# A change to a kernel

A Trainium2 kernel in raw Bass. Each change is traced through the code before it is run; then its result is given, and at the end why.

## The inputs

The reference program's inputs, by name, type and shape:

~~~text
x: float32 [3125, 128]
src: int32 [103125]
dst: int32 [103125]
edge_attr_10: float32 [103125, 10]
edge_attr_4: float32 [103125, 4]
edge_weight: float32 [103125]
node_vec1: float32 [3125, 1]
L0_gnn_W_neigh1: float32 [128, 128]
L0_gnn_b_neigh1: float32 [128]
L0_gnn_W_self1: float32 [128, 128]
L0_gnn_b_self1: float32 [128]
L0_gnn_W_neigh2: float32 [128, 128]
L0_gnn_b_neigh2: float32 [128]
L0_gnn_W_self2: float32 [128, 128]
L0_gnn_b_self2: float32 [128]
L1_gnn_W1: float32 [128, 128]
L1_gnn_b1: float32 [128]
L1_gnn_W2: float32 [128, 64]
L1_gnn_b2: float32 [64]
L1_gnn_W3: float32 [64, 128]
L1_gnn_b3: float32 [128]
L1_gnn_W4: float32 [128, 128]
L1_gnn_b4: float32 [128]
L2_gnn_W_fc1: float32 [10, 100]
L2_gnn_W_fc2: float32 [100, 128]
L2_gnn_W_sc0: float32 [32, 32]
L2_gnn_W_sc1: float32 [32, 32]
L2_gnn_W_l1_0: float32 [32, 32]
L2_gnn_W_l1_1: float32 [32, 32]
L2_gnn_W_l2_0: float32 [64, 32]
L2_gnn_W_l2_1: float32 [64, 32]
L2_gnn_W_alpha: float32 [64, 1]
L3_gnn_ip_w1: float32 [128, 256]
L3_gnn_ip_b1: float32 [256]
L3_gnn_ip_ln_w: float32 [256]
L3_gnn_ip_ln_b: float32 [256]
L3_gnn_ip_w2: float32 [256, 128]
L3_gnn_ip_b2: float32 [128]
L3_gnn_pn_w: float32 [128]
L3_gnn_pn_b: float32 [128]
L3_gnn_ta_w1: float32 [1, 128]
L3_gnn_ta_b1: float32 [128]
L3_gnn_ta_ln_w: float32 [128]
L3_gnn_ta_ln_b: float32 [128]
L3_gnn_ta_w2: float32 [128, 128]
L3_gnn_ta_b2: float32 [128]
L3_gnn_g1_w: float32 [128, 128]
L3_gnn_g1_att_src: float32 [4, 32]
L3_gnn_g1_att_dst: float32 [4, 32]
L3_gnn_g1_ew: float32 [128, 128]
L3_gnn_g1_att_edge: float32 [4, 32]
L3_gnn_g1_b: float32 [128]
L3_gnn_g2_w: float32 [128, 128]
L3_gnn_g2_att_src: float32 [4, 32]
L3_gnn_g2_att_dst: float32 [4, 32]
L3_gnn_g2_ew: float32 [128, 128]
L3_gnn_g2_att_edge: float32 [4, 32]
L3_gnn_g2_b: float32 [128]
L3_gnn_n1_w: float32 [128]
L3_gnn_n1_b: float32 [128]
L3_gnn_n2_w: float32 [128]
L3_gnn_n2_b: float32 [128]
~~~

## The kernel

This version passes the check below. Parts that the changes do not touch are left out, as marked.

~~~python
from contextlib import ExitStack
import numpy as np
import concourse.bass as bass
from concourse import mybir
F32 = mybir.dt.float32
I32 = mybir.dt.int32
BF16 = mybir.dt.bfloat16
F16 = mybir.dt.float16
F8 = mybir.dt.float8e4
U8 = mybir.dt.uint8
ALU = mybir.AluOpType
ACT = mybir.ActivationFunctionType
AX = mybir.AxisListType.X
P = 128
# ... lines 15 to 17 left out
MUL = 32
HEADS = 4
C = D // HEADS
BUCKETS = -(-N // P)
NP = BUCKETS * P
TILES = -(-E // P)
EP = TILES * P
RUN = TILES
ITEMS = TILES + BUCKETS - 1
RING = 16
TURNS = -(-ITEMS // RING)
ITEMS_RUN = TURNS * RING
IBLK = -(-ITEMS_RUN // P)
IPAD = IBLK * P
ZR = 13
ZTURNS = RUN // ZR
assert ZTURNS * ZR == RUN
ZLOOK = 42
ZCOLS = ZLOOK * ZR
ZTILES = TILES - ZCOLS
ZQUADS = ZTILES // 4
assert ZQUADS * 4 == ZTILES
# ... lines 40 to 47 stand in the diff
CHUNKS = [(c, min(c + 512, NP)) for c in range(0, NP, 512)]
SLOT = 3232
MID = NP // 2
GROUP = 4
# ... lines 52 to 59 left out
assert EA_SPLITS * SPLIT * P == 10 * EW and TW_SPLITS * SPLIT * P == 3 * EW
assert EW >= EP
# ... lines 62 to 66 left out
assert CBLOCKS * CDIGITS >= BUCKETS
# ... lines 68 to 73 left out
WEIGHTS = ["wn1", "ws1", "wn2", "ws2", "gcn0", "gcn1", "gcn2", "gcn3", "wy", "wsc", "wl2a", "wl2b",
           "walpha", "wfc2", "ipw1a", "ipw1b", "ipw2a", "ipw2b", "taw2", "gw0", "gw1", "ident"]
VECS = ["bn1", "bs1", "bn2", "bs2", "gb0", "gb1", "gb2", "gb3", "ipb1a", "ipb1b", "lnwa", "lnwb", "lnba",
        "lnbb", "ipb2", "pnw", "pnb", "tab2", "g1b", "g2b", "n1w", "n1b", "n2w", "n2b"]
def gnn_kernel(nc, io, out):
    with ExitStack() as ctx:
# ... lines 80 to 82 left out
        def S(name):
            if name not in sems:
                sems[name] = ctx.enter_context(nc.semaphore(name))
            return sems[name]
        def dram(name, shape, dt=F32):
            return nc.dram_tensor(name, shape, dt).ap()
        ps = ctx.enter_context(nc.psum_tensor("ps", [P, 8 * 512], F32))
        acc = ps[:, 0:NP]
        side = ps[:, 7 * 512:8 * 512]
# ... lines 92 to 95 left out
        ident = w["ident"]
# ... lines 97 to 104 left out
        mem = sb("mem", [P, 7 * SLOT + 20 * RUN])
        big = mem[:, 0:7 * SLOT]
        G = [big[:, i * SLOT:i * SLOT + NP] for i in range(7)]
        edge = mem[:, 7 * SLOT:7 * SLOT + 20 * RUN]
        fillw = edge[:, 0:8 * RUN]
        ae = edge[:, 8 * RUN:16 * RUN]
        z = edge[:, 16 * RUN:20 * RUN]
        dloc = sb("dloc", [P, IPAD])
        srcI = sb("srcI", [P, IPAD], I32)
        src_scan = sb("src_scan", [P, RUN], I32)
        keep = sb("keep", [P, RUN])
        still = sb("still", [P, RUN])
        bk_row = sb("bk_row", [1, ITEMS_RUN], I32)
        quad_row = sb("quad_row", [1, ITEMS_RUN // GROUP], I32)
        rings = sb("rings", [P, 2 * RING * P])
        rows = rings[:, 0:RING * P]
        hot = rings[:, RING * P:2 * RING * P]
        idx_ring = sb("idx_ring", [P, RING], I32)
        node = sb("node", [P, 24 * BUCKETS])
        def nd(i, k=1):
            return node[:, i * BUCKETS:(i + k) * BUCKETS]
        nodeid, cnt, rowptr, nextptr, deg, invdeg, has, dinv = (nd(i) for i in range(8))
        a8, aeloop8 = nd(8, 8), nd(16, 8)
# ... lines 128 to 134 stand in the diff
        root, rstd = spread[:, 0:BUCKETS], spread[:, BUCKETS:2 * BUCKETS]
        var_ps = ps[:, 8 * 512 - BUCKETS:8 * 512]
        over = gat[:, 0:BUCKETS + 1]
        quad_tile = gat[0:1, 4 * BUCKETS:4 * BUCKETS + ITEMS_RUN // GROUP].bitcast(I32)
        quad_word = gat[0:1, 4 * BUCKETS + ITEMS_RUN // GROUP:4 * BUCKETS + 2 * (ITEMS_RUN // GROUP)].bitcast(I32)
        first_tiles = rings[0:1, 2 * IPAD - ITEMS_RUN:2 * IPAD].bitcast(I32)
        acc1 = ps[:, P:NP + P]
        flag = sb("flag", [1, 1], I32)
        item_f, thresh = rows[:, 0:8 * IBLK], rows[:, P:P + BUCKETS]
        item_i = sb("item_i", [P, 2 * IBLK], I32)
        thresh_i = sb("thresh_i", [P, BUCKETS - 1], I32)
        keepT = sb("keepT", [8, 2 * P])
        carry = hot[0:8, 0:P + 1]
        carry_in = sb("carry_in", [P, 8])
        rp_d = dram("rp_d", [NP + P])
        item_d = dram("item_d", [2, IPAD], I32)
        alt_tab = dram("alt_tab", [NP, D])
        nodevec_d = dram("nodevec_d", [2, NP])
        tabs = [dram(f"tab{i}", [NP, RW if i else D]) for i in range(3)]
        rows_d = dram("rows_d", [P, (FRONT + ITEMS_RUN + GROUP) * D])
# ... lines 155 to 161 stand in the diff
        tw16_d = dram("tw16_d", [9, EW], BF16)
        hid_w_d = dram("hid_w_d", [3, 10, 100], BF16)
        tw1_w_d = dram("tw1_w_d", [3, 3, P], BF16)
        ae_d = dram("ae_d", [EW, 8])
        def cut(a, k):
            return a.rearrange("p (a b) -> p a b", b=k)
        deg_bc, xT, attr_bc = G[0], G[1], G[5]
        tile_row = G[2][0:1, 0:IPAD].bitcast(I32)
        parts16 = [mem[:, 4 * SLOT + i * CSPLIT:4 * SLOT + (i + 1) * CSPLIT].bitcast(BF16) for i in range(3)]
        rest = rings[:, 0:NP]
        rest_narrow = cut(rings[:, 0:BUCKETS * H2], H2)
        high_narrow, middle_narrow = (cut(parts16[0], P)[:, :, i * H2:(i + 1) * H2] for i in range(2))
        low_narrow = cut(parts16[2], P)[:, :, 0:H2]
        fold = mem[:, 7 * SLOT + 20 * RUN - COUNTS - P:7 * SLOT + 20 * RUN - COUNTS]
        assert 4 * SLOT + 3 * CSPLIT <= 7 * SLOT + 20 * RUN - COUNTS - P
        counts = mem[:, 7 * SLOT + 20 * RUN - COUNTS:7 * SLOT + 20 * RUN].bitcast(F8) \
            .rearrange("p (s d) -> p s d", s=BUCKETS)
        assert 4 * SLOT + 3 * CSPLIT <= 7 * SLOT + 20 * RUN - COUNTS
        src_hot = mem[:, 2 * SLOT:2 * SLOT + CRING * CW // 2].bitcast(BF16)
        dst_hot = hot[:, 0:CRING * P // 2].bitcast(BF16)
        packed = [mem[:, 2 * SLOT + CRING * CW // 2 + i * CW:2 * SLOT + CRING * CW // 2 + (i + 1) * CW].bitcast(I32)
                  for i in range(2)]
        times16_at = 2 * SLOT + CRING * CW // 2 + 2 * CW
        times16 = mem[:, times16_at:times16_at + CW].bitcast(I32)
# ... lines 186 to 191 left out
        at_col = 5 * SLOT - 4 * IPAD - CW // 2
        node_iota16 = mem[:, at_col:at_col + CW // 2].bitcast(F16)
        src_f, src_col, src_weight, src_tmp = (mem[:, at_col + CW // 2 + i * IPAD:at_col + CW // 2 + (i + 1) * IPAD]
                                               for i in range(4))
        assert times16_at + CW + CDIGITS * CW // 4 <= at_col
        tw_ring = G[3][0:27, 2 * TW_COLS:3 * TW_COLS].bitcast(BF16)
        split_at = 4 * SLOT + 3 * CSPLIT + 160
# ... lines 199 to 202 left out
        assert split_at + 2 * SPLIT + 3 * SPLIT // 2 <= 7 * SLOT + 20 * RUN - COUNTS - P
        tw_act, tw_th = (G[2][:, IPAD + i * 2 * TW_COLS:IPAD + (i + 1) * 2 * TW_COLS] for i in range(2))
        ae_ring = G[2][:, IPAD + 4 * TW_COLS:IPAD + 4 * TW_COLS + RING * 8]
        taln_kept = G[5][:, CSPLIT:CSPLIT + D]
# ... lines 207 to 213 stand in the diff
        sums_from_1 = mem[:, 7 * SLOT - 256:7 * SLOT + 2 * NP]
        alphaT, convT = edge[:, 0:NP], edge[:, NP:2 * NP]
        sh_rows = edge[:, 0:IBLK * 512]
        shT = edge[:, 3 * NP:3 * NP + 4 * IPAD]
        after = 3 * NP + 4 * IPAD
        msg_ring = edge[:, after:after + 2 * GROUP * 256]
        mul_tmp = edge[:, after + 2 * GROUP * 256:after + 2 * GROUP * 256 + GROUP * 192]
        assert after + 2 * GROUP * 256 + GROUP * 192 <= 20 * RUN
        slot6 = 6 * SLOT + RING * P
        hid_ring = big[0:100, slot6:slot6 + 2 * GROUP * P]
        w_ring = G[3][:, 0:2 * GROUP * P]
        dot_sum = big[:, slot6 + 2 * GROUP * P:slot6 + 2 * GROUP * P + GROUP * MUL]
        pT = edge[:, 0:4 * IPAD]
        zhot = big[:, SLOT:SLOT + ZR * P].bitcast(BF16)
        zhotT = big[:, SLOT + ZR * P:SLOT + 2 * ZR * P].bitcast(BF16)
        zwork = big[:, SLOT + 2 * ZR * P:3 * SLOT]
        zprod, zmask = zwork[:, 0:ZR * 4 * BUCKETS], zwork[:, 1300:1300 + ZR * BUCKETS]
        zsum, zrest = zwork[:, 1632:1632 + 4 * ZR], zwork[:, 1700:1800]
        ztab = zwork[:, 1800:1950].bitcast(BF16)
        ident16, iota16 = zwork[:, 1952:2016].bitcast(BF16), zwork[:, 2016:2080].bitcast(F16)
        src_low, src_high = G[6][:, 0:ZCOLS], G[6][:, RUN:RUN + ZCOLS]
        src_look = src_scan[:, 0:ZCOLS]
        src_tiles = srcI[:, 0:TQUADS * 4]
        tile_at = 6 * SLOT + 2 * RUN
        tile_ring = [mem[:, a:a + GROUP * RW].rearrange("p (t f) -> p t f", f=RW)
                     for a in (tile_at, tile_at + GROUP * RW, tile_at + 2 * GROUP * RW, 3 * SLOT - GROUP * RW)]
        assert tile_at + 3 * GROUP * RW <= 7 * SLOT
        assert SLOT + 2 * ZR * P + 2080 <= 3 * SLOT - GROUP * RW
        edgew = G[6][:, 3 * ITEMS_RUN:3 * ITEMS_RUN + 4 * D]
        z_v, run_v = (a.rearrange("p (j h) -> p j h", h=4) for a in (z, run))
        fill_v, ae_v = (a.rearrange("p (j h) -> p j h", h=8) for a in (fillw, ae))
# ... lines 245 to 296 left out
        def _(sp):
            def load(dst, src, sem="loads"):
                sp.dma_start(dst, src).then_inc(S(sem), 16)
# ... lines 300 to 316 left out
            sp.dma_start(rp_d[NP:NP + P].rearrange("(p b) -> p b", p=P), small[:, 0:1]).then_inc(S("node_out"), 16)
# ... lines 318 to 350 left out
            def store_table(i):
                sp.wait_ge(S("table_rows"), i)
                sp.dma_start(tabs[i - 1].rearrange("(b p) f -> p b f", p=P),
                             G[4].rearrange("p (b f) -> p b f", f=D)).then_inc(S("table_out"), 16)
# ... lines 355 to 378 left out
            load(deg_bc, nodevec_d[0:1, :].to_broadcast([P, NP]), "nodevec_in")
            load(attr_bc, io["attr"].to_broadcast([P, NP]), "nodevec_in")
            store_table(1)
            load(tile_row, item_d[1:2, :], "item_in")
# ... lines 383 to 386 left out
            def feature_step(i, g):
                def features(u, n, at):
                    sp.dma_start(ea_ring[:, u * P:(u + n) * P], ea16_d[:, bass.ds(at, n * P)].unsqueeze(1)
                                 .to_broadcast([30, 3, n * P])).then_inc(S(f"load_in{g}"), 16)
# ... lines 391 to 401 left out
            def edge_turn(i, last=False):
                for g in range(QUADS):
# ... lines 404 to 408 left out
                    sp.dma_start(tw_ring[:, g % 2 * TW_COLS:(g % 2 + 1) * TW_COLS],
                                 tw16_d[:, bass.ds(i * (QUADS * TW_COLS) + g * TW_COLS, TW_COLS)].unsqueeze(1)
                                 .to_broadcast([9, 3, TW_COLS])).then_inc(S(f"tw_in{g % 2}"), 16)
# ... lines 412 to 423 left out
            store_terms(TURNS - 1, STEPS + 3)
            sp.wait_ge(S("ae_out"), 16 * (TURNS + 1))
# ... lines 426 to 431 stand in the diff
                             a8.rearrange("p (b h) -> p b h", h=8)[:, :, 0:4]).then_inc(S("table_out"), 16)
                sp.wait_ge(S("table_rows"), 2 + g)
                sp.dma_start(tabs[1 + g].rearrange("(b p) f -> p b f", p=P)[:, :, 0:D],
                             G[4].rearrange("p (b f) -> p b f", f=D)).then_inc(S("table_out"), 16)
# ... lines 436 to 443 left out
            for g in range(2):
# ... lines 445 to 457 left out
                with sp.Fori(-(-ZQUADS // 4), TQUADS // 4) as i:
# ... lines 459 to 461 left out
                for q in range(TQUADS // 4 * 4, TQUADS):
# ... lines 463 to 470 left out
        def _(pool):
# ... lines 472 to 479 left out
            def gather(dst, table, index, sem):
                pool.indirect_dma_start(dst, None, table, bass.IndirectOffsetOnAxis(index, 0)).then_inc(S(sem), 16)
# ... lines 482 to 490 left out
            def split(x, parts):
# ... lines 492 to 496 left out
                then(pool.tensor_tensor(x, x, parts[0], ALU.subtract))
                then(pool.tensor_copy(parts[1], x))
                then(pool.tensor_tensor(parts[2], x, parts[1], ALU.subtract))
# ... lines 500 to 513 left out
            def node_gather(dst, table, sem, width):
                for b in range(BUCKETS):
                    gather(dst[:, b * width:(b + 1) * width], table, end_i[:, b:b + 1], sem)
# ... lines 517 to 526 left out
            for c in range(IBLK):
                gather(sh_rows[:, c * 512:(c + 1) * 512], io["ea4_rows"], item_i[:, IBLK + c:IBLK + c + 1], "sh_rows")
            pool.wait_ge(S("table_out"), 16)
# ... lines 530 to 536 left out
            def gather_tiles(g, a, b):
                for t in range(a, b):
                    slot, q = t // GROUP % 4, t // GROUP
                    if t % GROUP == 0 and (q >= 4 or g):
                        pool.wait_ge(S(f"tile_out{slot}"), tiles_out(g, slot, q // 4))
                        if q >= 4:
                            pool.wait_ge(S(f"terms_out{slot}"), terms_out(g, slot, min(q - 4, (ZQUADS - 1 - slot) // 4 * 4)))
                    gather(tile_ring[slot][:, t % GROUP, :], tabs[1 + g], src_tiles[:, t:t + 1], f"row_in{slot}")
            pool.wait_ge(S("scan_loads"), 64)
# ... lines 546 to 575 stand in the diff
                for a, b in CHUNKS:
                    for k, (wt, x) in enumerate(pairs):
                        last = pe.matmul(ps[:, a:b], wt, x[:, a:b], start=(k == 0), stop=(k == len(pairs) - 1))
                last.then_inc(S(sem), 1)
            def turn(x, sem):
                for b in range(BUCKETS):
                    last = pe.transpose(ps[:, b * P:(b + 1) * P], x[:, b * P:(b + 1) * P], ident)
                last.then_inc(S(sem), 1)
            def item_turn(x, sem):
                for c in range(IBLK):
                    xc = x[:, c * 512:(c + 1) * 512].rearrange("p (e h) -> p h e", h=4)
                    for h in range(4):
                        k = 4 * c + h
                        last = pe.transpose(ps[:, k * P:(k + 1) * P], xc[:, h, :], ident)
                last.then_inc(S(sem), 1)
            def norm(xs, n):
# ... lines 592 to 604 left out
                for a, b in CHUNKS:
                    for j in range(a // P, b // P):
                        last = pe.matmul(ps[:, j * P:(j + 1) * P], rstd[:, j:j + 1].to_broadcast([P, P]), ident, start=True,
                                         stop=True, skip_group_check=True)
                    last.then_inc(S("norm_scale"), 1)
            def small_turn(n, k):
                pe.wait_ge(S("scan_last"), n)
# ... lines 612 to 617 stand in the diff
                                     skip_group_check=True)
                return last
            def gather_pass(n):
                clear()
                with pe.Fori(0, TURNS) as i:
                    for u in range(RING):
# ... lines 624 to 627 left out
                        pe.matmul(ps[:, bass.ds(b * P, P)], rows[:, u * P:(u + 1) * P], hot[:, u * P:(u + 1) * P],
                                  start=False, stop=False, skip_group_check=True).then_inc(S("alt_item_done"), 1)
            def weighted_pass(m):
                clear()
                with pe.Fori(0, TURNS) as i:
                    for g in range(QUADS):
                        one_bucket = pe.value_load(quad_row[0:1, bass.ds(i * QUADS + g, 1)], min_val=0, max_val=BUCKETS)
                        def product(place, u):
                            return pe.matmul(ps[:, bass.ds(place, P)], hot[:, u * P:(u + 1) * P],
# ... lines 637 to 703 left out
            pe.transpose(side[0:8, 0:P], small[:, 32:40], ident).then_inc(S("setup_ps"), 1)
            pe.matmul(ps[:, 0:2], ones[:, 0:P], small[:, 16:18], start=True, stop=True).then_inc(S("setup_ps"), 1)
            pe.wait_ge(S("tw_prep"), 1)
            pe.matmul(ps[:, 8:11], ones[:, 0:P], small[:, 22:25], start=True, stop=True).then_inc(S("setup_ps"), 1)
            pe.wait_ge(S("tw_prep"), 2)
            pe.transpose(ps[0:3, 128:256], small[:, 29:32], ident).then_inc(S("setup_ps"), 1)
# ... lines 710 to 881 left out
            def find_sources(g):
                before = ZLOOK * g
                if g == 0:
                    pe.sem_inc(S("zhot_ps"), 2)
                    pe.sem_inc(S("z_ps"), 2)
                z_steps(pe, [(lambda i, k, s: z_transposes(i, k, s, before), 0),
                             (lambda i, k, s: z_products(i, k, s, before), 1)], 1)
# ... lines 889 to 892 left out
            small_turn(1, 8)
# ... lines 894 to 899 left out
            for g in range(2):
# ... lines 901 to 903 left out
                for b in range(BUCKETS):
                    last = pe.matmul(side[:, b * 8:(b + 1) * 8], G[1][:, b * P:(b + 1) * P], att[:, 8 * g:8 * g + 8],
                                     start=True, stop=True, skip_group_check=True)
                last.then_inc(S("a8_ps"), 1)
                turn(G[1], "rowsT")
# ... lines 909 to 917 stand in the diff
                pe.wait_ge(S("columns"), g + 2)
                weighted_pass(g)
# ... lines 920 to 925 left out
            for c, (a, b) in enumerate(CHUNKS):
                pe.wait_ge(S("layer_done"), 3 + c + 1)
                for k in range(a, b, P):
                    last = pe.transpose(ps[:, k:k + P], G[0][:, k:k + P], ident)
                last.then_inc(S("outT"), 1)
        @block.scalar
        def _(act):
# ... lines 933 to 940 left out
            def rows_out(n):
                act.wait_ge(S("rowsT"), n)
                if n > 1:
                    act.wait_ge(S("table_out"), 16 + 32 * (n - 2))
# ... lines 945 to 951 left out
            def unpack(b):
                column = counts[:, :, b * P:(b + 1) * P]
                below = small[:, 1:2]
# ... lines 955 to 976 left out
            def high(n, a, b, done):
                act.wait_ge(S("y"), done)
                if n in NARROW:
                    nc.scalar.copy(high_narrow[:, a // P:b // P, :],
                                   cut(G[2][:, a:b], P)[:, :, 0:H2]).then_inc(S("high_part"), 1)
# ... lines 982 to 1030 left out
            def copy_w(i, k, g):
                hold(act, S("w_ps"), k + 3)
                hold(act, S("msg"), k + 1)
                for j in range(GROUP):
                    src = ps[:, 512 + j * P:512 + (j + 1) * P]
                    dst = w_ring[:, ((g % 2) * GROUP + j) * P:((g % 2) * GROUP + j + 1) * P]
                    nc.scalar.activation(dst[:, 0:2 * MUL], src[:, 0:2 * MUL], ACT.Copy,
                                         scale=shT[:, bass.ds(k * (4 * GROUP) + 4 * j, 1)])
                a, b = (cut(t, P)[:, :, 2 * MUL:P] for t in (w_ring[:, (g % 2) * 512:(g % 2 + 1) * 512],
# ... lines 1040 to 1056 left out
            act.wait_ge(S("run8"), 1)
            act.dma_start(seg_d.rearrange("(p j) h -> p (j h)", p=P), fillw).then_inc(S("seg_zeroed"), 16)
# ... lines 1059 to 1062 left out
            act.wait_ge(S("run8"), 2)
            act.dma_start(run8_d.rearrange("(p j) h -> p (j h)", p=P), fillw).then_inc(S("run8_out"), 16)
            norm([(G[0], G[2]), (G[1], G[3])], 4)
            norm([(G[0], G[2])], 5)
            for g in range(2):
# ... lines 1068 to 1071 left out
                    act.sem_inc(S("zhotT"), 2)
                def copy_hot(i, k, s):
                    act.wait_ge(S("zhot_ps"), k + (ZLOOK * g + 3))
# ... lines 1075 to 1080 stand in the diff
                act.wait_ge(S("z_out"), 16 * (g + 1))
# ... lines 1082 to 1100 stand in the diff
                    k = i * QUADS + q
                    one_bucket = act.value_load(quad_row[0:1, bass.ds(k, 1)], min_val=0, max_val=BUCKETS)
                    with act.If(one_bucket > 0):
# ... lines 1104 to 1116 left out
                with act.Fori(0, TQUADS // 4) as i:
                    for q in range(QUADS):
                        load_rows(i, q, lambda slot: i * 16 + tiles_out(g, slot, 1 if slot <= q else 0))
# ... lines 1120 to 1125 stand in the diff
            norm([(G[0], G[2])], 8)
            act.wait_ge(S("table_out"), 16 + 32 * 2)
            for c, (a, b) in enumerate(CHUNKS):
# ... lines 1129 to 1131 left out
        def _(dve):
            vec = nc.vector
            count = [0]
            def link(ins):
                count[0] += 1
                ins.then_inc(S("dve_link"), 1)
                dve.wait_ge(S("dve_link"), count[0])
            def wide(a, k):
                return a.unsqueeze(2).to_broadcast([P, a.shape[1], k])
            vec.memset(zeros[:], 0.0)
            vec.memset(small[:, 1:2], -7.5 / CBASE)
            vec.memset(ones[:, 0:P], 1.0 / P)
# ... lines 1144 to 1149 stand in the diff
            link(vec.tensor_tensor(keep[:], prev, cur, ALU.is_equal))
            link(vec.tensor_tensor_scan(still[:], keep[:], keep[:], 1.0, ALU.mult, ALU.mult))
            vec.tensor_copy(small[:, 32:40], still[:, RUN - 1:RUN].to_broadcast([P, 8])).then_inc(S("setup"), 1)
            dve.wait_ge(S("setup_ps"), 1)
            link(vec.tensor_copy(keepT[:, 0:P], side[0:8, 0:P]))
            link(vec.tensor_scalar(keepT[:, P:2 * P], keepT[:, 0:P], 1.0, BIG, ALU.subtract, ALU.mult))
            dve.wait_ge(S("iotas"), 3)
            for b in range(BUCKETS):
                link(vec.tensor_scalar(hot[:, 0:RUN], first, nodeid[:, b:b + 1], None, ALU.is_lt, ALU.add,
                                       accum_out=cnt[:, b:b + 1]))
            link(vec.tensor_scalar(cnt, cnt, 1.0, 0.0, ALU.subtract, ALU.max))
            vec.tensor_copy(rowsel, cnt).then_inc(S("setup"), 1)
            dve.wait_ge(S("setup_ps"), 2)
            w1b1, lnw = small[:, 20:22], small[:, 18:19]
            link(vec.tensor_tensor(w1b1, small[:, 16:18], ps[:, 0:2], ALU.subtract))
            vec.tensor_tensor(small[:, 22:24], w1b1, w1b1[:, 0:1].to_broadcast([P, 2]), ALU.mult)
            vec.tensor_tensor(small[:, 24:25], w1b1[:, 1:2], w1b1[:, 1:2], ALU.mult).then_inc(S("tw_prep"), 1)
            dve.wait_ge(S("setup_ps"), 3)
            link(vec.tensor_copy(small[:, 25:28], ps[:, 8:11]))
            link(vec.tensor_scalar(small[:, 28:29], small[:, 26:27], 2.0, None, ALU.mult))
            vec.tensor_tensor(small[:, 29:31], w1b1, lnw.to_broadcast([P, 2]), ALU.mult)
            vec.tensor_copy(small[:, 31:32], small[:, 19:20]).then_inc(S("tw_prep"), 1)
# ... lines 1172 to 1176 left out
            vec.tensor_reduce(attw[:], cut(edgew[:, 0:2 * D], C), AX, ALU.add).then_inc(S("tw_prep"), 1)
            link(vec.tensor_scalar(t_var, t_time, small[:, 25:26], small[:, 28:29], ALU.mult, ALU.add))
            link(vec.tensor_tensor(t_var, t_var, t_time, ALU.mult))
            vec.tensor_scalar(t_var, t_var, small[:, 27:28], 0.0, ALU.add, ALU.max).then_inc(S("tw_prep"), 1)
            dve.wait_ge(S("tw_std"), 1)
            vec.memset(t_one, 1.0)
            link(vec.reciprocal(t_var, t_var))
            vec.tensor_tensor(t_time, t_time, t_var, ALU.mult).then_inc(S("tw_prep"), 1)
            dve.wait_ge(S("ptr_rows"), 16 * BUCKETS)
            link(vec.tensor_copy(G[3], G[2].bitcast(I32)))
            link(vec.tensor_tensor(cut(G[3], P), cut(G[3], P), wide(nodeid, P), ALU.is_lt))
            link(vec.tensor_reduce(deg, cut(G[3], P), AX, ALU.add))
            vec.scalar_tensor_tensor(rowptr, cnt, float(P), deg, ALU.mult, ALU.add).then_inc(S("setup"), 1)
            dve.wait_ge(S("setup"), 3)
            dve.wait_ge(S("rp_in"), 32)
            vec.tensor_tensor(deg, nextptr, rowptr, ALU.subtract).then_inc(S("setup"), 1)
            dve.wait_ge(S("setup"), 4)
            link(vec.tensor_scalar(invdeg, deg, 1.0, None, ALU.max))
            link(vec.reciprocal(invdeg, invdeg))
            link(vec.tensor_scalar(has, deg, 1.0, None, ALU.min))
            link(vec.tensor_scalar(cnt, nextptr, 1.0, 0.0, ALU.subtract, ALU.max))
            link(vec.tensor_copy(end_i, cnt))
            link(vec.tensor_scalar(cnt, has, 1.0, -FAR, ALU.subtract, ALU.mult))
# ... lines 1200 to 1202 left out
            vec.reciprocal(dinv, dinv).then_inc(S("setup"), 1)
# ... lines 1204 to 1231 left out
            vec.tensor_tensor(cut(G[3][:, 0:IPAD], P), cut(G[3][:, 0:IPAD], P), wide(item_off, P),
                              ALU.subtract).then_inc(S("setup"), 1)
# ... lines 1234 to 1238 left out
            vec.tensor_copy(srcI[:], ps[:, 1024:1024 + IPAD]).then_inc(S("setup"), 1)
# ... lines 1240 to 1249 left out
            with dve.Fori(0, TURNS) as i:
                for u in range(RING):
# ... lines 1252 to 1255 left out
                    vec.tensor_scalar(dst_hot[:, c * P:(c + 1) * P], node_iota16[:, 0:P],
                                      dloc[:, bass.ds(i * RING + u, 1)], src_weight[:, bass.ds(i * RING + u, 1)],
                                      ALU.is_equal, ALU.mult).then_inc(S("count_ready"), 1)
# ... lines 1259 to 1261 left out
            vec.tensor_scalar(flag[:], side[0:1, 0:1], (E - LOST) / P, None, ALU.is_lt).then_inc(S("flag"), 1)
            alt = alt_flag(dve)
            def item_columns(dst, n):
                vec.tensor_copy(dst.rearrange("p (c k h) -> p c h k", c=IBLK, h=4),
                                ps[:, 0:4 * IPAD].rearrange("p (c h k) -> p c h k", c=IBLK, h=4)).then_inc(S("columns"), 1)
# ... lines 1267 to 1291 left out
            def sum_rows(n):
# ... lines 1293 to 1300 left out
                with dve.Else():
                    dve.wait_ge(S("high_part"), pass_done(n))
                    if n in NARROW:
                        vec.tensor_tensor(rest_narrow, cut(G[2], P)[:, :, 0:H2], high_narrow,
                                          ALU.subtract).then_inc(S("rest"), 1)
                        dve.wait_ge(S("middle_part"), n + 1)
                        vec.tensor_tensor(low_narrow, rest_narrow, middle_narrow, ALU.subtract).then_inc(S("low_part"), 1)
                    else:
                        vec.tensor_tensor(rest, G[2], parts16[0], ALU.subtract).then_inc(S("rest"), 1)
                        dve.wait_ge(S("middle_part"), n + 1)
                        vec.tensor_tensor(parts16[2], rest, parts16[1], ALU.subtract).then_inc(S("low_part"), 1)
# ... lines 1312 to 1334 left out
            def norm(xs, n, ready=None):
# ... lines 1336 to 1341 left out
                vec.reciprocal(rstd, root).then_inc(S("norm_rstd"), 1)
# ... lines 1343 to 1436 left out
            def add_together(k, g, one_bucket):
                dve.wait_ge(S("sums_ps"), k + 3)
                dve.wait_ge(S("summed"), k * GROUP + 2 * GROUP)
                dst, o = sums_from_1[:, bass.ds(one_bucket * 256, 256)], sums_at(g, 0)
                vec.tensor_tensor(dst, dst, ps[:, o:o + 256], ALU.add).then_inc(S("summed"), GROUP)
            def add_tile(k, g, j, bucket_from_1):
                dst, o = sums_from_1[:, bass.ds(bucket_from_1 * 256, 256)], sums_at(g, j)
                dve.wait_ge(S("sums_ps"), k + 3)
                dve.wait_ge(S("summed"), k * GROUP + (j + 2 * GROUP))
                vec.tensor_tensor(dst, dst, ps[:, o:o + 256], ALU.add).then_inc(S("summed"), 1)
# ... lines 1447 to 1497 left out
            scans = [0]
            def across(dst, k, penal, op0, op1, init):
                scans[0] += 1
                n = scans[0]
                link(vec.memset(carry[:, 0:1], init))
                vec.tensor_copy(small[:, 32:32 + k], dst[:, RUN - 1, 0:k]).then_inc(S("scan_last"), 1)
                dve.wait_ge(S("scan_lastT"), n)
                vec.tensor_tensor_scan(carry[0:k, 1:P + 1], keepT[0:k, (P if penal else 0):(2 * P if penal else P)],
                                       side[0:k, 0:P], init, op0, op1).then_inc(S("scan_carry"), 1)
                dve.wait_ge(S("scan_carryT"), n)
                link(vec.tensor_copy(carry_in[:, 0:k], side[:, 256:256 + k]))
                for h in range(k):
# ... lines 1510 to 1515 stand in the diff
                dve.wait_ge(S("ae_in"), 16)
                for h in range(8):
                    last = vec.tensor_tensor_scan(fill_v[:, :, h], keep[:], ae_v[:, :, h], 0.0, ALU.mult, ALU.add)
                link(last)
                across(fill_v, 8, False, ALU.mult, ALU.add, 0.0).then_inc(S("run8"), 1)
            def zhots(i, k, s, g):
                dve.wait_ge(S("zhot_ps"), k + (ZLOOK * g + 1))
                for j in range(ZR):
                    last = vec.tensor_scalar(zhot[:, (s * ZR + j) * P:(s * ZR + j + 1) * P], iota16,
                                             src_low[:, bass.ds(k * ZR + j, 1)], None, ALU.is_equal)
                last.then_inc(S("zhot"), 1)
            def select(i, k, s, g):
                n = k + ZLOOK * g
                vec.tensor_tensor(cut(zmask, BUCKETS), iota[:, 0:BUCKETS].unsqueeze(1).to_broadcast([P, ZR, BUCKETS]),
                                  wide(src_high[:, bass.ds(k * ZR, ZR)], BUCKETS),
                                  ALU.is_equal).then_inc(S("zmask"), 1)
                dve.wait_ge(S("z_ps"), n + 3)
                dve.wait_ge(S("zmask"), n + 1)
                for a in range(0, ZR, 5):
                    b = min(a + 5, ZR)
                    last = vec.tensor_tensor(cut(zprod[:, a * 100:b * 100], 4), cut(z_candidates(a, b), 4),
                                             wide(zmask[:, a * BUCKETS:b * BUCKETS], 4), ALU.mult)
# ... lines 1538 to 1540 left out
                vec.tensor_reduce(cut(zsum, 4), zprod.rearrange("p (j s h) -> p j h s", j=ZR, h=4), AX,
# ... lines 1542 to 1544 left out
            def find_sources(g, asrc):
                dve.wait_ge(S("table_rows"), 2 + g)
                link(vec.tensor_scalar(src_low.bitcast(I32), src_look, 7, None, ALU.arith_shift_right))
                link(vec.tensor_copy(src_high, src_low.bitcast(I32)))
                link(vec.tensor_copy(src_low, src_look))
                link(vec.scalar_tensor_tensor(src_low, src_high, -float(P), src_low, ALU.mult, ALU.add))
                rest_v = cut(zrest, 4)
                parts = [ztab[:, i * 100:(i + 1) * 100] for i in range(3)]
                link(vec.tensor_copy(cut(parts[0], 4), asrc))
                link(vec.tensor_tensor(rest_v, asrc, cut(parts[0], 4), ALU.subtract))
                link(vec.tensor_copy(parts[1], zrest))
                link(vec.tensor_tensor(parts[2], zrest, parts[1], ALU.subtract))
                link(vec.tensor_copy(ident16, ident))
                link(vec.tensor_copy(iota16, iota[:]))
                if g == 0:
                    dve.sem_inc(S("z_masked"), 1)
                    dve.sem_inc(S("z_taken"), 1)
                z_steps(dve, [(lambda i, k, s: zhots(i, k, s, g), 0), (lambda i, k, s: select(i, k, s, g), 2)], 2)
                dve.wait_ge(S("z_taken"), ZLOOK * (g + 1) + 1)
# ... lines 1564 to 1573 left out
            for g in range(2):
                a8v, loop8 = cut(a8, 8), cut(aeloop8, 8)
                asrc, adst, aloop = a8v[:, :, 0:4], a8v[:, :, 4:8], loop8[:, :, 4 * g:4 * g + 4]
# ... lines 1577 to 1633 stand in the diff
                dve.wait_ge(S("gatT"), g + 1)
                link(vec.scalar_tensor_tensor(G[0], acc, v[f"g{g + 1}b"], G[0], ALU.add, ALU.add))
                vec.tensor_scalar(G[0], G[0], 10.0, -10.0, ALU.min, ALU.max).then_inc(S("norm_in"), 1)
# ... lines 1637 to 1641 left out
                if g == 0:
                    vec.tensor_scalar(G[0], G[0], 1.0, None, ALU.subtract).then_inc(S("gat_in"), 1)
                    dve.wait_ge(S("gat_in"), 2)
            vec.scalar_tensor_tensor(G[0], G[0], 1.0, G[3], ALU.subtract, ALU.add).then_inc(S("norm_in"), 1)
            norm([(G[0], G[2])], 8, "layer_done")
def layouts(x):
# ... lines 1648 to 1651 left out
    dst = np.full(EP + 1, NP, np.int32)
    dst[0] = -1
    dst[1:E + 1] = x["dst"]
    src = pad(x["src"], EP)
# ... lines 1656 to 1668 left out
    for c in range(3):
        at, to = (wl2a, 2 * MUL + MUL * c) if c < 2 else (wl2b, 0)
        at[np.ix_(to + u, mixed[c])] = wl1[:MUL]
# ... lines 1672 to 1718 left out
def kernel(**inputs):
# ... lines 1720 to 1723 left out
    io = {k: nc.dram_tensor(f"in_{k}", a.shape, mybir.dt.from_np(a.dtype), kind="ExternalInput").ap()
# ... lines 1725 to 1729 left out
~~~

## The check

Each version is built for the chip and then run in the instruction-level simulator with its race detector on. The run must end, and the outputs must be finite and agree with the reference within bounds. A version can fail by a data race, a semaphore race, a deadlock, NaN or inf, wrong values, a read of memory that it has not written, or a refusal by the build. The simulator fills memory that was never written with NaN and refuses most reads of bytes that still belong to an earlier tile.

## Change 1, to the kernel above

~~~diff
--- before.py
+++ after.py
@@ -40,8 +40,7 @@
 TQUADS = -(-TILES // 4)
 FRONT = 32
 RW = D + HEADS
-ZMAX_AT = (316, 292)
-SEG_AFTER, PROB_AFTER, SSEG_AFTER = 8, 60, 60
+PROB_AT = 312
 BIG = 1e30
 FAR = float(1 << 20)
 LN_EPS = 1e-5
@@ -128,7 +127,7 @@
         nodei = sb("nodei", [P, 3 * BUCKETS], I32)
         rowsel, end_i, start_i = (nodei[:, i * BUCKETS:(i + 1) * BUCKETS] for i in range(3))
         gat = sb("gat", [P, 24 * BUCKETS])
-        zmax, sseg, ploop, rs = (gat[:, 4 * i * BUCKETS:4 * (i + 1) * BUCKETS] for i in range(4))
+        seg8, (ploop, rs) = gat[:, 0:8 * BUCKETS], (gat[:, 4 * i * BUCKETS:4 * (i + 1) * BUCKETS] for i in (2, 3))
         am = gat[:, 16 * BUCKETS:24 * BUCKETS]
         small = sb("small", [P, 48])
         spread = rings[:, 2 * RING * P - 2 * BUCKETS:2 * RING * P]
@@ -155,7 +154,6 @@
         z_d = dram("z_d", [EP, 4])
         seg_d = dram("seg_d", [EP, 8])
         run8_d = dram("run8_d", [EP, 8])
-        run4_d = [dram(f"run4_{i}", [EP, 4]) for i in range(4)]
         p_d = [dram(f"p_{i}", [EP, 4]) for i in range(2)]
         tw_d = dram("tw_d", [3, EW])
         ea16_d = dram("ea16_d", [30, EW], BF16)
@@ -207,7 +205,8 @@
         tw1_ps, tw2_ps = ps[:, 2 * 512:3 * 512], ps[:, 3 * 512:4 * 512]
         run = big[:, 5 * SLOT:5 * SLOT + 4 * RUN]
         pen_keep = big[:, 6 * SLOT:6 * SLOT + RUN]
-        pen_still = big[:, 6 * SLOT + RUN:6 * SLOT + 2 * RUN]
+        pen_next = big[:, 6 * SLOT + 1:6 * SLOT + 1 + RUN]
+        pen_still, pen_until = (big[:, 7000 + i * RUN:7000 + (i + 1) * RUN] for i in range(2))
         prob_rows = big[:, SLOT:SLOT + IBLK * 512]
         ea_ring = big[0:90, 6 * SLOT:6 * SLOT + RING * P // 2].bitcast(BF16)
         sums, scT = edge[:, 0:2 * NP], edge[:, 2 * NP:3 * NP]
@@ -426,6 +425,8 @@
             sp.wait_ge(S("layer_done"), 3)
             load(ae, ae_d[0:EP].rearrange("(p j) h -> p (j h)", p=P), "ae_in")
             load(src_tiles, io["src_tiles"], "scan_loads")
+            load(small[0:P - 1, 40:42].bitcast(I32), io["dst_ext"][RUN:P * RUN].rearrange("(p j) -> p j", j=RUN)[:, 0:2],
+                 "ends_in")
             def store_gat(g):
                 sp.wait_ge(S("a8"), g + 1)
                 sp.dma_start(tabs[1 + g].rearrange("(b p) f -> p b f", p=P)[:, :, D:RW],
@@ -546,30 +547,21 @@
             pool.wait_ge(S("run8_out"), 16)
             node_gather(aeloop8, run8_d, "aeloop_rows", 8)
             for g in range(2):
-                pool.wait_ge(S("table_out"), 16 + 32 * (g + 1))
-                at = ZMAX_AT[g]
-                gather_tiles(g, 0, at)
-                pool.wait_ge(S("runmax_out"), 16 * (g + 1))
-                node_gather(zmax, run4_d[2 * g], "zmax_rows", 4)
-                gather_tiles(g, at, at + SEG_AFTER)
-                at += SEG_AFTER
                 pool.wait_ge(S("am"), 2 * g + 1)
                 pool.wait_ge(S("seg_zeroed"), 16)
                 for b in range(BUCKETS):
                     pool.indirect_dma_start(
                         seg_d, bass.IndirectOffsetOnAxis(start_i[:, b:b + 1], 0), am[:, b * 8:(b + 1) * 8], None,
                         bounds_check=EP - 1, oob_is_err=False).then_inc(S("seg_out"), 16)
-                gather_tiles(g, at, at + PROB_AFTER)
-                at += PROB_AFTER
+                pool.wait_ge(S("table_out"), 16 + 32 * (g + 1))
+                gather_tiles(g, 0, PROB_AT)
                 pool.wait_ge(S("p_out"), 16 * (g + 1))
                 for c in range(IBLK):
                     gather(prob_rows[:, c * 512:(c + 1) * 512], p_d[g].rearrange("(t e) h -> t (e h)", e=P),
                            item_i[:, IBLK + c:IBLK + c + 1], "prob_rows")
-                gather_tiles(g, at, at + SSEG_AFTER)
-                at += SSEG_AFTER
-                pool.wait_ge(S("runsum_out"), 16 * (g + 1))
-                node_gather(sseg, run4_d[2 * g + 1], "sseg_rows", 4)
-                gather_tiles(g, at, TQUADS * GROUP)
+                gather_tiles(g, PROB_AT, TQUADS * GROUP)
+                pool.wait_ge(S("run8_out"), 16 * (g + 2))
+                node_gather(seg8, run8_d, "seg_rows", 8)
         @block.tensor
         def _(pe):
             def dense(pairs, sem):
@@ -612,6 +604,13 @@
                 pe.transpose(side[0:k, 0:P], small[:, 32:32 + k], ident).then_inc(S("scan_lastT"), 1)
                 pe.wait_ge(S("scan_carry"), n)
                 pe.transpose(side[:, 256:256 + k], carry[0:k, 0:P], ident[0:k, 0:k]).then_inc(S("scan_carryT"), 1)
+            def small_turn_back(n):
+                pe.wait_ge(S("scan_last"), n)
+                for i in range(2):
+                    last = pe.transpose(side[0:4, i * P:(i + 1) * P], small[:, 32 + 4 * i:36 + 4 * i], ident)
+                last.then_inc(S("scan_lastT"), 1)
+                pe.wait_ge(S("scan_carry"), n)
+                pe.transpose(side[:, 256:260], carry[0:4, 1:P + 1], ident[0:4, 0:4]).then_inc(S("scan_carryT"), 1)
             def clear():
                 for k in range(BUCKETS + 1):
                     last = pe.matmul(ps[:, k * P:(k + 1) * P], zeros[:], zeros[:], start=True, stop=False,
@@ -909,9 +908,10 @@
                 pe.wait_ge(S("a8"), g + 1)
                 pe.wait_ge(S("table_rows"), 2 + g)
                 find_sources(g)
-                small_turn(2 + 3 * g, 4)
-                small_turn(3 + 3 * g, 8)
-                small_turn(4 + 3 * g, 4)
+                small_turn(2 + 4 * g, 8)
+                small_turn(3 + 4 * g, 4)
+                small_turn_back(4 + 4 * g)
+                small_turn(5 + 4 * g, 4)
                 pe.wait_ge(S("prob_rows"), 16 * IBLK * (g + 1))
                 pe.wait_ge(S("table_rows"), 2 + g)
                 item_turn(prob_rows, "columns_ps")
@@ -1075,6 +1075,9 @@
                     act.wait_ge(S("z_ps"), k + (ZLOOK * g + 1))
                     nc.scalar.copy(zhotT[:, s * ZR * P:(s + 1) * ZR * P], zhot_ps[s]).then_inc(S("zhotT"), 1)
                 z_steps(act, [(copy_hot, 0)], 0)
+                act.wait_ge(S("seg_out"), 16 * BUCKETS * (g + 1))
+                act.wait_ge(S("run8_out"), 16 * (g + 1))
+                act.dma_start(fillw, seg_d.rearrange("(p j) h -> p (j h)", p=P)).then_inc(S("fill_in"), 16)
                 act.wait_ge(S("z_taken"), ZLOOK * (g + 1) + 1)
                 act.dma_start(z_d[ZTILES * P:EP].rearrange("(p j) h -> p (j h)", p=P),
                               z[:, 0:ZCOLS * 4]).then_inc(S("z_out"), 16)
@@ -1082,19 +1085,12 @@
                 for slot in range(4):
                     act.wait_ge(S(f"terms_out{slot}"), 16 * (g + 1) * ((ZQUADS - slot + 3) // 4))
                 act.dma_start(z, z_d.rearrange("(p j) h -> p (j h)", p=P)).then_inc(S("scan_in"), 16)
-                act.wait_ge(S("runmax"), g + 1)
-                act.dma_start(run4_d[2 * g].rearrange("(p j) h -> p (j h)", p=P), run).then_inc(S("runmax_out"), 16)
-                act.wait_ge(S("am"), 2 * g + 2)
-                nc.scalar.activation(ploop, ploop, ACT.Exp).then_inc(S("ploop"), 1)
-                act.wait_ge(S("seg_out"), 16 * BUCKETS * (g + 1))
-                act.wait_ge(S("run8_out"), 16)
-                act.dma_start(fillw, seg_d.rearrange("(p j) h -> p (j h)", p=P)).then_inc(S("scan_in"), 16)
                 act.wait_ge(S("alpha"), g + 1)
                 nc.scalar.activation(z, z, ACT.Exp).then_inc(S("prob"), 1)
                 act.wait_ge(S("prob"), g + 1)
                 act.dma_start(p_d[g].rearrange("(p j) h -> p (j h)", p=P), z).then_inc(S("p_out"), 16)
-                act.wait_ge(S("runsum"), g + 1)
-                act.dma_start(run4_d[2 * g + 1].rearrange("(p j) h -> p (j h)", p=P), run).then_inc(S("runsum_out"), 16)
+                act.wait_ge(S("run8"), 3 + g)
+                act.dma_start(run8_d.rearrange("(p j) h -> p (j h)", p=P), fillw).then_inc(S("run8_out"), 16)
                 def load_rows(i, q, tiles_done):
                     for slot in range(4):
                         hold(act, S(f"tile_out{slot}"), tiles_done(slot))
@@ -1120,6 +1116,8 @@
                 for i in range(TQUADS // 4, TURNS):
                     for q in range(QUADS):
                         load_rows(i, q, lambda slot: tiles_out(g, slot, (min(i * QUADS + q, TQUADS - 1) - slot) // 4 + 1))
+                act.wait_ge(S("am"), 2 * g + 2)
+                nc.scalar.activation(ploop, ploop, ACT.Exp).then_inc(S("ploop"), 1)
                 norm([(G[0], G[2])], 6 + g)
                 act.wait_ge(S("elu_min"), g + 1)
                 nc.scalar.activation(G[2], G[2], ACT.Exp).then_inc(S("elu_exp"), 1)
@@ -1144,6 +1142,7 @@
             vec.memset(ones[:, P:2 * P], 0.5 / P)
             vec.memset(eps[:], LN_EPS)
             link(vec.memset(small[:, 0:1], float(E)))
+            link(vec.memset(small[:, 40:42], 0.0))
             dve.wait_ge(S("scan_loads"), 48)
             link(vec.tensor_copy(big[:, SLOT:SLOT + 3 * RUN], big[:, 0:3 * RUN].bitcast(I32)))
             prev, cur, first = (big[:, SLOT + i * RUN:SLOT + (i + 1) * RUN] for i in range(3))
@@ -1510,6 +1509,21 @@
                     last = vec.scalar_tensor_tensor(dst[:, :, h], pen_still if penal else still[:],
                                                     carry_in[:, h:h + 1], dst[:, :, h], op0, op1)
                 return last
+            def across_back(dst):
+                scans[0] += 1
+                n = scans[0]
+                link(vec.memset(carry[:, P:P + 1], -BIG))
+                link(vec.tensor_copy(small[:, 36:40], pen_until[:, 0:1].to_broadcast([P, 4])))
+                vec.tensor_copy(small[:, 32:36], dst[:, 0, 0:4]).then_inc(S("scan_last"), 1)
+                dve.wait_ge(S("scan_lastT"), n)
+                vec.tensor_tensor_scan(carry[0:4, 0:P][:, ::-1], side[0:4, P:2 * P][:, ::-1], side[0:4, 0:P][:, ::-1],
+                                       -BIG, ALU.add, ALU.max).then_inc(S("scan_carry"), 1)
+                dve.wait_ge(S("scan_carryT"), n)
+                link(vec.tensor_copy(carry_in[:, 0:4], side[:, 256:260]))
+                for h in range(4):
+                    last = vec.scalar_tensor_tensor(dst[:, :, h], pen_until, carry_in[:, h:h + 1], dst[:, :, h],
+                                                    ALU.add, ALU.max)
+                return last
             def run_ae():
                 vec.memset(fillw, 0.0).then_inc(S("run8"), 1)
                 dve.wait_ge(S("seg_zeroed"), 16)
@@ -1577,57 +1591,68 @@
                 dve.wait_ge(S("a8_ps"), g + 1)
                 vec.tensor_copy(a8, side[:, 0:8 * BUCKETS]).then_inc(S("a8"), 1)
                 dve.wait_ge(S("a8"), g + 1)
-                find_sources(g, asrc)
-                dve.wait_ge(S("scan_in"), 32 * g + 16)
-                link(vec.tensor_tensor(z_v, z_v, ae_v[:, :, 4 * g:4 * g + 4], ALU.add))
-                link(vec.tensor_scalar(pen_keep, keep[:], 1.0, BIG, ALU.subtract, ALU.mult))
-                link(vec.tensor_scalar(pen_still, still[:], 1.0, BIG, ALU.subtract, ALU.mult))
-                for h in range(4):
-                    last = vec.tensor_tensor_scan(run_v[:, :, h], pen_keep, z_v[:, :, h], -BIG, ALU.add, ALU.max)
-                link(last)
-                across(run_v, 4, True, ALU.add, ALU.max, -BIG).then_inc(S("runmax"), 1)
-                zm, pl, sg, amv = cut(zmax, 4), cut(ploop, 4), cut(sseg, 4), cut(am, 8)
-                link(vec.tensor_scalar(cnt, has, 1.0, BIG, ALU.subtract, ALU.mult))
+                pl, amv, seg = cut(ploop, 4), cut(am, 8), cut(seg8, 8)
+                sg, zm = seg[:, :, 0:4], seg[:, :, 4:8]
                 if g == 0:
                     dve.wait_ge(S("aeloop_rows"), 16 * BUCKETS)
                     link(vec.tensor_tensor(cut(aeloop8, 8), cut(aeloop8, 8), wide(invdeg, 8), ALU.mult))
                     link(vec.tensor_tensor(cut(aeloop8, 8), cut(aeloop8, 8), wide(has, 8), ALU.mult))
-                dve.wait_ge(S("zmax_rows"), 16 * BUCKETS * (g + 1))
-                link(vec.tensor_tensor(zm, zm, wide(has, 4), ALU.mult))
-                link(vec.tensor_tensor(zm, zm, wide(cnt, 4), ALU.add))
-                link(vec.tensor_tensor(pl, asrc, aloop, ALU.add))
-                link(vec.tensor_tensor(zm, zm, pl, ALU.max))
-                link(vec.tensor_tensor(zm, zm, adst, ALU.add))
-                link(vec.tensor_tensor(pl, pl, adst, ALU.add))
-                link(vec.tensor_copy(amv[:, :, 0:4], adst))
-                vec.scalar_tensor_tensor(amv[:, :, 4:8], zm, 0.2, zm, ALU.mult, ALU.max).then_inc(S("am"), 1)
-                dve.wait_ge(S("am"), 2 * g + 1)
+                link(vec.tensor_tensor(amv[:, :, 4:8], asrc, aloop, ALU.add))
+                link(vec.tensor_tensor(pl, amv[:, :, 4:8], adst, ALU.add))
                 link(vec.scalar_tensor_tensor(pl, pl, 0.2, pl, ALU.mult, ALU.max))
-                vec.tensor_tensor(pl, pl, amv[:, :, 4:8], ALU.subtract).then_inc(S("am"), 1)
-                dve.wait_ge(S("scan_in"), 32 * (g + 1))
+                vec.tensor_copy(amv[:, :, 0:4], adst).then_inc(S("am"), 1)
+                find_sources(g, asrc)
+                link(vec.tensor_scalar(pen_keep, keep[:], 1.0, BIG, ALU.subtract, ALU.mult))
+                link(vec.tensor_scalar(pen_still, still[:], 1.0, BIG, ALU.subtract, ALU.mult))
+                if g == 0:
+                    dve.wait_ge(S("ends_in"), 16)
+                    link(vec.tensor_copy(small[:, 42:44], small[:, 40:42].bitcast(I32)))
+                    link(vec.tensor_tensor(small[:, 44:45], small[:, 42:43], small[:, 43:44], ALU.is_equal))
+                link(vec.tensor_scalar(pen_next[:, RUN - 1:RUN], small[:, 44:45], 1.0, BIG, ALU.subtract, ALU.mult))
+                vec.tensor_tensor_scan(pen_until[:, ::-1], pen_next[:, ::-1], pen_next[:, ::-1], 0.0, ALU.min, ALU.min)
+                dve.wait_ge(S("fill_in"), 16 * (g + 1))
                 for h in range(8):
                     last = vec.tensor_tensor_scan(fill_v[:, :, h], keep[:], fill_v[:, :, h], 0.0, ALU.mult, ALU.add)
                 link(last)
                 link(across(fill_v, 8, False, ALU.mult, ALU.add, 0.0))
+                dve.wait_ge(S("scan_in"), 16 * (g + 1))
+                link(vec.tensor_tensor(z_v, z_v, ae_v[:, :, 4 * g:4 * g + 4], ALU.add))
+                for h in range(4):
+                    last = vec.tensor_tensor_scan(run_v[:, :, h], pen_keep, z_v[:, :, h], -BIG, ALU.add, ALU.max)
+                link(last)
+                link(across(run_v, 4, True, ALU.add, ALU.max, -BIG))
+                for h in range(4):
+                    last = vec.tensor_tensor_scan(run_v[:, ::-1, h], pen_next[:, ::-1], run_v[:, ::-1, h], -BIG, ALU.add,
+                                                  ALU.max)
+                link(last)
+                link(across_back(run_v))
+                top = fill_v[:, :, 4:8]
+                link(vec.tensor_tensor(top, top, run_v, ALU.max))
+                link(vec.tensor_tensor(top, top, fill_v[:, :, 0:4], ALU.add))
+                link(vec.scalar_tensor_tensor(top, top, 0.2, top, ALU.mult, ALU.max))
                 link(vec.tensor_tensor(z_v, z_v, fill_v[:, :, 0:4], ALU.add))
                 link(vec.scalar_tensor_tensor(z, z, 0.2, z, ALU.mult, ALU.max))
-                link(vec.tensor_tensor(z_v, z_v, fill_v[:, :, 4:8], ALU.subtract))
+                link(vec.tensor_tensor(z_v, z_v, top, ALU.subtract))
                 vec.tensor_scalar(z, z, 0.0, None, ALU.min).then_inc(S("alpha"), 1)
                 dve.wait_ge(S("prob"), g + 1)
-                dve.wait_ge(S("runmax_out"), 16 * (g + 1))
                 for h in range(4):
-                    last = vec.tensor_tensor_scan(run_v[:, :, h], keep[:], z_v[:, :, h], 0.0, ALU.mult, ALU.add)
+                    last = vec.tensor_tensor_scan(fill_v[:, :, h], keep[:], z_v[:, :, h], 0.0, ALU.mult, ALU.add)
                 link(last)
-                across(run_v, 4, False, ALU.mult, ALU.add, 0.0).then_inc(S("runsum"), 1)
+                across(fill_v, 4, False, ALU.mult, ALU.add, 0.0).then_inc(S("run8"), 1)
                 dve.wait_ge(S("columns_ps"), g + 2)
                 item_columns(pT, g + 2)
                 weighted_pass(1 + g, g)
-                dve.wait_ge(S("sseg_rows"), 16 * BUCKETS * (g + 1))
+                dve.wait_ge(S("seg_rows"), 16 * BUCKETS * (g + 1))
+                link(vec.tensor_scalar(cnt, has, 1.0, BIG, ALU.subtract, ALU.mult))
+                link(vec.tensor_tensor(zm, zm, wide(has, 4), ALU.mult))
+                link(vec.tensor_tensor(zm, zm, wide(cnt, 4), ALU.add))
+                link(vec.tensor_tensor(zm, zm, pl, ALU.max))
+                vec.tensor_tensor(pl, pl, zm, ALU.subtract).then_inc(S("am"), 1)
+                link(vec.tensor_tensor(sg, sg, wide(has, 4), ALU.mult))
                 dve.wait_ge(S("ploop"), g + 1)
-                link(vec.tensor_tensor(sg, sg, wide(has, 4), ALU.mult))
                 link(vec.tensor_tensor(sg, sg, pl, ALU.add))
-                link(vec.tensor_scalar(sseg, sseg, 1e-16, None, ALU.add))
-                link(vec.reciprocal(rs, sseg))
+                link(vec.tensor_scalar(cut(rs, 4), sg, 1e-16, None, ALU.add))
+                link(vec.reciprocal(rs, rs))
                 link(vec.tensor_tensor(cut(G[2], C), cut(G[4], C), wide(ploop, C), ALU.mult))
                 link(vec.tensor_tensor(G[2], G[2], acc1, ALU.add))
                 vec.tensor_tensor(cut(G[2], C), cut(G[2], C), wide(rs, C), ALU.mult).then_inc(S("gat_rows"), 1)
~~~

### Trace

1. Hunks in order.
- Constants: `ZMAX_AT`, `SEG_AFTER` and the rest give way to `PROB_AT = 312`.
- `gat` views: `seg8` covers 8*BUCKETS columns; `ploop` and `rs` keep theirs.
- `run4_d` is removed.
- `pen_next` is `pen_keep` shifted by one; `pen_still` and `pen_until` move to `big` column 7000.
- SP: new load of `small[0:P-1, 40:42]`, semaphore `ends_in`.
- Pool: the seg scatter comes first, then tiles to 312, `prob_rows`, the remaining tiles, and `seg8` gathered from `run8_d`.
- PE: `small_turn_back`; four scan turns per g.
- ACT: `fill_in` load moved earlier; `run8_d` is stored from `fillw`; the `ploop` Exp moves later.
- DVE: memset of `small[:, 40:42]`, `across_back`, and a reordered layer body in which `fill_v` holds the probability sums.

2. Sizes. `zrest` has 100 columns for 4*BUCKETS, so BUCKETS = 25, NP = 3200. `RUN` is a multiple of 13, `RUN-546` a multiple of 4, and `run` needs 4*RUN within a slot. The assert on `20 * RUN` then leaves RUN = 806: ITEMS 830, ITEMS_RUN 832, IBLK 7, IPAD 896, and after+2816 = 16000 <= 16120. ZQUADS is 65.

3. Do the moved penalties collide? `pen_still` is 7000..7806 and `pen_until` 7806..8612. `prob_rows` ends at 3232+3584 = 6816, and `tile_ring[3]` starts at 9696-528 = 9168. `zwork` (6560 on) does overlap, but the penalties are written after `find_sources`, whose DVE part ends with `dve.wait_ge(S("z_taken"), ZLOOK * (g + 1) + 1)`. `pen_next` ends at 6*SLOT+807, below `tile_at`. These places close, as far as the printed lines go.

4. The boundary test. Row p of the load starts at `dst_ext[(p+1)*806]`, which is the dst of that partition's last edge; the next word is the dst of the following edge. Partition 127 keeps the memset zeros, so it compares equal and takes a penalty of 0, and the carry of -BIG supplies the end. The memset is linked in the DVE stream, and SP issues the load after `layer_done` 3. DVE waits `ends_in` 16 at g = 0. Whether columns 40 to 44 are used elsewhere in left-out lines is not visible.

5. Scan numbering. DVE: `run_ae` is n = 1; at g = 0, fill is 2, run 3, back 4, sum 5; at g = 1, 6 to 9. PE: `2 + 4 * g` through `5 + 4 * g`, with k = 8, 4, back, 4. Each gives one `scan_lastT` and one `scan_carryT`. The backward carry also has the right shift: `carry[0:4, 1:P + 1]` hands partition p the value of p+1. The numbering matches.

6. Operands of the new scan: `side[0:4, P:2 * P][:, ::-1], side[0:4, 0:P][:, ::-1]` are both in PSUM, where `across` pairs SBUF `keepT` with one PSUM input. The Trainium skill's PSUM page says a VectorE instruction may take at most one tensor input from PSUM, and that a second one is read as zeros without an error. This is a real fault on the chip: the backward carry would use 0 in place of each first-column maximum. The page names no build-time refusal. The result could still be near the reference, since a shared shift of the maximum cancels in softmax, though here the shift would not be the same for all edges of a run. It stays a candidate for a refusal or for wrong values.

7. Does the early scatter deadlock? DVE signals `am` 2g+1 before `find_sources`; Pool scatters, giving `seg_out` 400*(g+1); ACT after the z steps waits for it and for `run8_out` 16*(g+1), then loads `fillw`. At g = 0, 16 is the first store; at g = 1, 32 is the g = 0 sum store. Pool reaches `p_out` after 312 tiles, more than the 260 that z needs from the rows. The `run8` count is 2 after `run_ae`, then 3 and 4, which ACT waits for as `3 + g`; Pool's `16 * (g + 2)` is 32 and 48. No cycle shows.

8. Reuse of DRAM. `run8_d` is rewritten at g = 0 after DVE has waited `aeloop_rows`, and at g = 1 after `seg_rows` of g = 0. `seg_d` is scattered again only after `am` 3, and DVE passed `fill_in` 16 before that. `am` is overwritten at g = 1 after the same wait. These close.

9. Who else uses the bytes of `fillw` while it is stored? `fillw = edge[:, 0:8 * RUN]` is edge columns 0..6448. `pT = edge[:, 0:4 * IPAD]` is 0..3584, the same bytes. The old code stored the sums from `run`, at `5 * SLOT`, outside `edge`; the change stores them from `fillw`.
ACT: `act.wait_ge(S("run8"), 3 + g)` then `act.dma_start(run8_d..., fillw).then_inc(S("run8_out"), 16)`.
DVE: `across(fill_v, 4, ...).then_inc(S("run8"), 1)`, then `dve.wait_ge(S("columns_ps"), g + 2)`, then `item_columns(pT, g + 2)`, whose first instruction copies PSUM into `pT`.

10. Can `columns_ps` imply the store has read its source? PE gives it after `prob_rows` 112*(g+1) and `table_rows`. Pool's `prob_rows` gathers wait only for `p_out`. `p_out` is the store of `z`, issued by ACT before the `run8` wait, so it says nothing of the later DMA. Pool's wait on `run8_out` comes after those gathers and after the later tiles, and only leads to `seg_rows`, which DVE awaits after `weighted_pass`. PE's fourth turn is completed before DVE signals `run8`, so it cannot follow the DMA either. No edge leads from completion of the `fillw` DMA to the `pT` write.

11. Trip at g = 0: `run8` reaches 3, ACT issues a store over 128 x 6448 fp32, about 3.3 MB. In parallel seven gathers, the transposes and the copy may run. The copy overwrites columns 0..3583 while the DMA may still read them. At g = 1 the same pair meets with `run8` 4. The Trainium skill's DMA page puts the ordering in the completion semaphore, and DVE does not wait on it here. A write against a DMA read in SBUF is unordered.

12. Remaining places. `ploop` is finished on DVE before `am` 2g+2, ACT exponentiates and gives `ploop` g+1, and DVE waits for it before the sum. `rs` is written linked. The penalties stay finite.

13. Weighing. The `fillw`/`pT` overlap lacks ordering on every schedule, so the race detector should meet it at g = 0. The two-PSUM scan comes earlier in the stream and could be refused by the build, but no printed rule makes it an error. The forecast is a data race, with refusal as the main alternative.

Verdict before the run: it fails with a data race (chance of passing: 7 in 100).

### Result

The version was refused by the build.

~~~text
AssertionError: tensor_tensor_scan: data0 and data1 cannot both be in PSUM
  line 1752, in kernel: gnn_kernel(nc, io, out)
  line 1129, in gnn_kernel: @block.vector
  line 1628, in _: link(across_back(run_v))
  line 1519, in across_back: vec.tensor_tensor_scan(carry[0:4, 0:P][:, ::-1], side[0:4, P:2 * P][:, ::-1], side[0:4, 0:P][:, ::-1],
~~~

## Why change 1 failed

Another version passed the same check. Against the failing version:

~~~diff
--- before.py
+++ after.py
@@ -222,7 +222,8 @@
         hid_ring = big[0:100, slot6:slot6 + 2 * GROUP * P]
         w_ring = G[3][:, 0:2 * GROUP * P]
         dot_sum = big[:, slot6 + 2 * GROUP * P:slot6 + 2 * GROUP * P + GROUP * MUL]
-        pT = edge[:, 0:4 * IPAD]
+        pT = big[:, 5 * SLOT:5 * SLOT + 4 * IPAD]
+        assert 4 * IPAD <= SLOT + RUN
         zhot = big[:, SLOT:SLOT + ZR * P].bitcast(BF16)
         zhotT = big[:, SLOT + ZR * P:SLOT + 2 * ZR * P].bitcast(BF16)
         zwork = big[:, SLOT + 2 * ZR * P:3 * SLOT]
@@ -1516,7 +1517,9 @@
                 link(vec.tensor_copy(small[:, 36:40], pen_until[:, 0:1].to_broadcast([P, 4])))
                 vec.tensor_copy(small[:, 32:36], dst[:, 0, 0:4]).then_inc(S("scan_last"), 1)
                 dve.wait_ge(S("scan_lastT"), n)
-                vec.tensor_tensor_scan(carry[0:4, 0:P][:, ::-1], side[0:4, P:2 * P][:, ::-1], side[0:4, 0:P][:, ::-1],
+                until = hot[0:4, 2 * P:3 * P]
+                link(vec.tensor_copy(until, side[0:4, P:2 * P]))
+                vec.tensor_tensor_scan(carry[0:4, 0:P][:, ::-1], until[:, ::-1], side[0:4, 0:P][:, ::-1],
                                        -BIG, ALU.add, ALU.max).then_inc(S("scan_carry"), 1)
                 dve.wait_ge(S("scan_carryT"), n)
                 link(vec.tensor_copy(carry_in[:, 0:4], side[:, 256:260]))
~~~

The new `across_back` issues `vec.tensor_tensor_scan(carry[0:4, 0:P][:, ::-1], side[0:4, P:2 * P][:, ::-1], side[0:4, 0:P][:, ::-1],` with both data operands cut from `side`. `side` is `ps[:, 7 * 512:8 * 512]`, and `ps` is a `psum_tensor`, so both inputs are PSUM. The builder asserts on this while the instruction is being made: "data0 and data1 cannot both be in PSUM". That comes before any race analysis.

The deciding rule is stated by the message. The Trainium skill's PSUM page states the matching rule for a VectorE instruction: at most one tensor input from PSUM. The existing `across` keeps it, because it pairs `keepT` in SBUF with `side[0:k, 0:P]`.

In the repair, `until = hot[0:4, 2 * P:3 * P]` and `link(vec.tensor_copy(until, side[0:4, P:2 * P]))` bring the penalties into SBUF, linked before the scan reads them as `until[:, ::-1]`. One PSUM input is left, so this cures the fault instead of silencing the check.

The move of `pT` out of `edge` plays no part in the refusal. It removes a separate overlap with `fillw`.

On a chip. The build refuses this version, so no program exists and nothing reaches a chip.

The trace in hindsight. Step 6 found the operands and the rule, then kept them only as "a candidate for a refusal or for wrong values" because "The page names no build-time refusal". Step 13 ranked the race first on the same ground. A build assertion comes before any run, and the operand breaks a stated engine rule on every schedule, so an input that the page says is read as zeros should have led. In the printed code `across` takes its first input from `keepT` in SBUF, whose first half is a copy of `side` made by `vec.tensor_copy(keepT[:, 0:P], side[0:8, 0:P])` and whose second half, the penalty, is computed from the first.

Steps 9 to 11 name a second fault: the `fillw` store against the `pT` write. No printed wait closes it, but whether it races is not run. The passing version lacks that overlap: `pT` now starts at `5 * SLOT` and, with the trace's 896 and 806, ends 3584 columns later, within `SLOT + RUN` = 4038. In the earlier kernel the sums were stored from `run`, outside `edge`.

To carry over. When a change adds a two-input VectorE instruction, resolve each tensor input to its memory through its view names; two PSUM inputs break a stated rule and, for `tensor_tensor_scan`, stop the build before any race can be reported.
